# Post-norm vision transformer block: patch embedding, masked attention, top-2 expert mixture

A Trainium2 kernel in raw Bass, and a series of changes to it. Each change is traced through the code, then its result is given.

The kernel handles 576 tokens as two halves of 288, each half being four tiles of 72 tokens (two images). Every engine has its own instruction queue, and counted semaphores order the queues. The tensor engine embeds patches, forms scores, values, router logits and expert products in the eight banks of `banks`; the scalar engine does the exponentials, squares, ReLUs and several copies out of PSUM; the vector engine does reductions, top-2 selection and gating. The transposed gates `gT` are spread over all 128 partitions into `gb`, whose rows scale the hidden rows `hid` before the second expert matmul. Banks are reused many times, and `experts_in` runs two pairs ahead of the ReLUs through the four banks of `p_hid`.

## The reference

~~~python
import numpy as np
import jax
import jax.numpy as jnp
def _softmax(x, axis=-1):
    return jax.nn.softmax(x, axis=axis)
def _gelu(x):
    return jax.nn.gelu(x, approximate=True)
def _silu(x):
    return jax.nn.silu(x)
def _sigmoid(x):
    return jax.nn.sigmoid(x)
def _layernorm(x, axis=-1, eps=1e-05):
    m = jnp.mean(x, axis=axis, keepdims=True)
    v = jnp.var(x, axis=axis, keepdims=True)
    return (x - m) / jnp.sqrt(v + eps)
def _scatter_add(tgt, idx, src, axis=0):
    return tgt.at[idx].add(src)
def _segment_sum(src, seg, n):
    return jax.ops.segment_sum(src, seg, n)
kernel_name = 'mk_vit_tower_postln_d1_tok_img256_r4_776b69'
def setup_inputs(seed: int=0):
    np.random.seed(seed)
    _w = jnp.asarray
    def _rec_inputs():
        import jax
        import jax.numpy as jnp
        _rk = jax.random.key(seed)
        x = -0.00016672 + 0.999947 * jax.random.normal(jax.random.fold_in(_rk, 1), (16, 3, 96, 96), jnp.float32)
        return x
    x = _rec_inputs()
    def _L0_tok_setup():
        import jax, jax.numpy as jnp
        import numpy as np
        PATCH = 16
        key = jax.random.key(seed)
        k1, k2, k3 = jax.random.split(key, 3)
        B, C, H, Wd = (64, 3, 96, 96)
        E = 64
        pdim = PATCH * PATCH * C
        x = jax.random.normal(k1, (B, C, H, Wd), dtype=jnp.float32)
        W = jax.random.normal(k2, (E, pdim), dtype=jnp.float32) * pdim ** (-0.5)
        b = jax.random.normal(k3, (E,), dtype=jnp.float32) * 0.01
        return {'x': x, 'W': W, 'b': b}
    _L0_tok_all = _L0_tok_setup()
    _L0_tok_in = {k: v for k, v in _L0_tok_all.items() if k in ('W', 'b')}
    del _L0_tok_all
    def _L0_attn_setup():
        import jax, jax.numpy as jnp
        import numpy as np
        import math
        B, N, D = (4, 1024, 64)
        key = jax.random.key(seed)
        k0, k1, k2, k3 = jax.random.split(key, 4)
        bound = math.sqrt(6.0 / D)
        return {'x': jax.random.normal(k0, (B, N, D), dtype=jnp.float32), 'Wq': jax.random.uniform(k1, (D, D), dtype=jnp.float32, minval=-bound, maxval=bound), 'Wk': jax.random.uniform(k2, (D, D), dtype=jnp.float32, minval=-bound, maxval=bound), 'Wv': jax.random.uniform(k3, (D, D), dtype=jnp.float32, minval=-bound, maxval=bound)}
    _L0_attn_all = _L0_attn_setup()
    _L0_attn_in = {k: v for k, v in _L0_attn_all.items() if k in ('Wq', 'Wk', 'Wv')}
    del _L0_attn_all
    def _L0_ffn_setup():
        import jax, jax.numpy as jnp
        import numpy as np
        B, S, H, F, E, K = (8, 1024, 64, 128, 16, 2)
        EPS = 1e-05
        key = jax.random.key(seed)
        ks = jax.random.split(key, 9)
        sc = 0.02
        return {'x': jax.random.normal(ks[0], (B, S, H), dtype=jnp.float32), 'gate_w': jax.random.normal(ks[1], (H, E), dtype=jnp.float32) * sc, 'gate_b': jnp.zeros((E,), dtype=jnp.float32), 'w1': jax.random.normal(ks[2], (E, H, F), dtype=jnp.float32) * sc, 'b1': jnp.zeros((E, F), dtype=jnp.float32), 'w2': jax.random.normal(ks[3], (E, F, H), dtype=jnp.float32) * sc, 'b2': jnp.zeros((E, H), dtype=jnp.float32), 'gamma': jnp.ones((H,), dtype=jnp.float32), 'beta': jnp.zeros((H,), dtype=jnp.float32)}
    _L0_ffn_all = _L0_ffn_setup()
    _L0_ffn_in = {k: v for k, v in _L0_ffn_all.items() if k in ('gate_w', 'gate_b', 'w1', 'b1', 'w2', 'b2', 'gamma', 'beta')}
    del _L0_ffn_all
    return {'x': x, 'L0_tok_W': _L0_tok_in['W'], 'L0_tok_b': _L0_tok_in['b'], 'L0_attn_Wq': _L0_attn_in['Wq'], 'L0_attn_Wk': _L0_attn_in['Wk'], 'L0_attn_Wv': _L0_attn_in['Wv'], 'L0_ffn_gate_w': _L0_ffn_in['gate_w'], 'L0_ffn_gate_b': _L0_ffn_in['gate_b'], 'L0_ffn_w1': _L0_ffn_in['w1'], 'L0_ffn_b1': _L0_ffn_in['b1'], 'L0_ffn_w2': _L0_ffn_in['w2'], 'L0_ffn_b2': _L0_ffn_in['b2'], 'L0_ffn_gamma': _L0_ffn_in['gamma'], 'L0_ffn_beta': _L0_ffn_in['beta']}
def reference(x, L0_tok_W, L0_tok_b, L0_attn_Wq, L0_attn_Wk, L0_attn_Wv, L0_ffn_gate_w, L0_ffn_gate_b, L0_ffn_w1, L0_ffn_b1, L0_ffn_w2, L0_ffn_b2, L0_ffn_gamma, L0_ffn_beta):
    import jax
    import jax.numpy as jnp
    def _L0_tok_ref(x, W, b):
        import jax, jax.numpy as jnp
        import numpy as np
        PATCH = 16
        B, C, H, Wd = x.shape
        p = PATCH
        nH, nW = (H // p, Wd // p)
        patches = x.reshape(B, C, nH, p, nW, p)
        patches = patches.transpose(0, 2, 4, 1, 3, 5)
        patches = patches.reshape(B, nH * nW, C * p * p)
        return jnp.einsum('bnk,ek->bne', patches, W) + b
    def _L0_attn_ref(x, Wq, Wk, Wv):
        import jax, jax.numpy as jnp
        import numpy as np
        import math
        B, N, D = (4, 1024, 64)
        q = x @ Wq.T
        k = x @ Wk.T
        v = x @ Wv.T
        n = x.shape[1]
        d_k = x.shape[2]
        mask = jnp.triu(jnp.ones((n, n), dtype=x.dtype), k=1)
        scale = jnp.asarray(1.0 / math.sqrt(d_k), dtype=x.dtype)
        s = (jnp.einsum('bnd,bmd->bnm', q, k) - (1.0 - mask) * 10000000000.0) * scale
        s = jax.nn.softmax(s, axis=1)
        return jnp.einsum('bnm,bmd->bnd', s, v)
    def _L0_ffn_ref(x, gate_w, gate_b, w1, b1, w2, b2, gamma, beta):
        import jax, jax.numpy as jnp
        import numpy as np
        B, S, H, F, E, K = (8, 1024, 64, 128, 16, 2)
        EPS = 1e-05
        gate_logits = x @ gate_w + gate_b
        topk_vals, topk_idx = jax.lax.top_k(gate_logits, K)
        topk_w = jax.nn.softmax(topk_vals, axis=-1)
        h = jax.nn.relu(jnp.einsum('bsh,ehf->bsef', x, w1) + b1)
        expert_out = jnp.einsum('bsef,efh->bseh', h, w2) + b2
        sel = jnp.take_along_axis(expert_out, topk_idx[:, :, :, None], axis=2)
        moe = jnp.sum(topk_w[..., None] * sel, axis=2)
        y = x + moe
        mu = jnp.mean(y, axis=-1, keepdims=True)
        var = jnp.var(y, axis=-1, keepdims=True)
        return (y - mu) / jnp.sqrt(var + EPS) * gamma + beta
    h = _L0_tok_ref(x, L0_tok_W, L0_tok_b)
    h = _layernorm(h + _L0_attn_ref(h, L0_attn_Wq, L0_attn_Wk, L0_attn_Wv), axis=-1)
    h = _layernorm(h + _L0_ffn_ref(h, L0_ffn_gate_w, L0_ffn_gate_b, L0_ffn_w1, L0_ffn_b1, L0_ffn_w2, L0_ffn_b2, L0_ffn_gamma, L0_ffn_beta), axis=-1)
    return h
_drawn_inputs = setup_inputs
def setup_inputs(seed=0):
    import zlib
    import numpy as np
    out = dict(_drawn_inputs(seed))
    spreads = {'L0_ffn_gate_b': (0.0, 0.1),
     'L0_ffn_b1': (0.0, 0.8),
     'L0_ffn_b2': (0.0, 0.284),
     'L0_ffn_gamma': (1.0, 0.2),
     'L0_ffn_beta': (0.0, 0.1)}
    factors = {'L0_tok_b': 3.612, 'L0_ffn_w1': 7.205, 'L0_ffn_w2': 5.336}
    for name, (base, spread) in spreads.items():
        noise = np.random.default_rng([zlib.crc32(name.encode()), seed]).standard_normal(out[name].shape)
        drawn = base * np.exp(spread * noise) if base else spread * noise
        out[name] = jnp.asarray(drawn.astype(out[name].dtype))
    for name, factor in factors.items():
        out[name] = (out[name] * factor).astype(out[name].dtype)
    return out
~~~

## The kernel

This version passes the check below.

~~~python
from contextlib import ExitStack
import concourse.bass as bass
from concourse import mybir
F32 = mybir.dt.float32
BF16 = mybir.dt.bfloat16
U32 = mybir.dt.uint32
ALU = mybir.AluOpType
ACT = mybir.ActivationFunctionType
AX_X = mybir.AxisListType.X
PATCH = 16
TOPK = 2
EPS = 1e-5
MASKED = -1.0e10
OTHER_IMAGE = -1.0e30
FAR = 4096.0
TABLES = "natural_log_exp_and_others"
WARM = 8
def vit_tower(nc: bass.Bass, x_kt, tokw, small, w1, w2b1, out):
    P, HALVES, CH, HT = x_kt.shape
    D = small.shape[0]
    PAIRS, F = w1.shape[1], w1.shape[2]
    E = 2 * PAIRS
    N = out.shape[1]
    TT = 2 * N
    NT = HT // TT
    SCALE = float(D) ** -0.5
    RING = 2
    assert P == 2 * D == F and NT * TT == HT and out.shape[0] * N == HALVES * HT and CH % 2 == 0
    with ExitStack() as ctx:
        def sb(name, shape, dt=F32):
            return ctx.enter_context(nc.sbuf_tensor(name, shape, dt))
        def sem(name):
            return ctx.enter_context(nc.semaphore(name))
        def bc(ap, shape):
            return ap.to_broadcast(shape)
        xk = sb("xk", [P, HALVES, CH, HT])
        tokwb_sb = sb("tokwb_sb", [P, CH * D + 1])
        tokw_sb = tokwb_sb[:, 0:CH * D].rearrange("p (c d) -> p c d", c=CH)
        tok_b = tokwb_sb[:, CH * D:CH * D + 1]
        small_sb = sb("small_sb", [D, small.shape[1]])
        w1_sb = sb("w1_sb", [P, PAIRS, F])
        w2b1_sb = sb("w2b1_sb", [F, E * D + E])
        w2_sb = w2b1_sb[:, 0:E * D].rearrange("f (e d) -> f e d", e=E)
        b1_sb = w2b1_sb[:, E * D:E * D + E]
        wq, wk, wv = (small_sb[:, D * k:D * (k + 1)] for k in range(3))
        o = 3 * D
        b2 = small_sb[0:E, o:o + D]
        o += D
        gate_w = small_sb[:, o:o + E]
        o += E
        gamma, beta = (small_sb[:, o + k:o + k + 1] for k in range(2))
        gate_b = small_sb[0:E, o + 2:o + 3]
        steps = sb("steps", [1, P])
        minus = sb("minus", [1, P])
        minus2 = sb("minus2", [1, P])
        ones = sb("ones", [1, P])
        first = sb("first", [1, TT])
        second = sb("second", [1, TT])
        first_far = sb("first_far", [1, TT])
        second_far = sb("second_far", [1, TT])
        ident = sb("ident", [TT, TT])
        cen2 = sb("cen2", [P, D])
        mask = sb("mask", [TT, TT])
        other = sb("other", [TT, TT])
        iota_e = sb("iota_e", [TT, E])
        eps_t = sb("eps_t", [TT, 1])
        zeros = sb("zeros", [P, 512], BF16)
        gcen = sb("gcen", [D, D])
        a2 = sb("a2", [P, 2, D])
        wv2 = sb("wv2", [P, D])
        cgc2 = sb("cgc2", [P, D])
        rows = sb("rows", [TT, D + E])
        betac, gbias = rows[:, 0:D], rows[:, D:D + E]
        hT = sb("hT", [P, HALVES, HT])
        tT = sb("tT", [P, HALVES, HT])
        nsmax = sb("nsmax", [TT, HALVES, NT])
        e_sb = sb("e_sb", [TT, HALVES, NT, TT])
        ssum = sb("ssum", [TT, HALVES, NT])
        srec = sb("srec", [TT, HALVES, NT])
        vs = sb("vs", [TT, HALVES, NT, D])
        sq = sb("sq", [TT, HALVES, 3, NT, D])
        var = sb("var", [TT, HALVES, 3, NT])
        lnv = sb("lnv", [TT, HALVES, 3, NT])
        rstd = sb("rstd", [TT, HALVES, 3, NT])
        y1d = sb("y1d", [TT, HALVES, NT, 2, D])
        yb = sb("yb", [TT, HALVES, NT, D])
        y1T = sb("y1T", [P, HALVES, HT])
        lg = sb("lg", [TT, HALVES, NT, E])
        top = sb("top", [TT, HALVES, NT, 8])
        topi = sb("topi", [TT, HALVES, NT, 8], U32)
        gd = sb("gd", [TT, HALVES, NT])
        gw = sb("gw", [TT, HALVES, NT, TOPK])
        gden = sb("gden", [TT, HALVES, NT])
        hot = sb("hot", [TT, HALVES, NT, TOPK, E])
        g = sb("g", [TT, HALVES, NT, E])
        gT = sb("gT", [E, HALVES, HT])
        gb = sb("gb", [P, HALVES, E, HT])
        hid = sb("hid", [F, HALVES, E, HT])
        moe = sb("moe", [P, HALVES, HT])
        y3 = sb("y3", [TT, HALVES, NT, D])
        fin = sb("fin", [TT, HALVES, NT, D])
        gates = nc.dram_tensor("gates", (HALVES, E, HT), F32, kind="Internal").ap()
        banks = ctx.enter_context(nc.psum_tensor("banks", [P, 8, 512], F32))
        def tiles(bank, width):
            return banks[0:TT, bank, 0:NT * width].rearrange("p (t d) -> p t d", t=NT)
        p_h = [banks[:, b, 0:HT] for b in (0, 4)]
        p_t = [banks[:, b, 0:HT] for b in (1, 5)]
        p_s = [tiles(b, TT) for b in (2, 6)]
        p_v = [tiles(b, D) for b in (3, 7)]
        p_y = [tiles(b, D) for b in (0, 4)]
        p_yT = [banks[:, b, 0:HT] for b in (1, 5)]
        p_lg = [tiles(b, E) for b in (2, 6)]
        p_gT = [banks[0:E, b, 0:HT] for b in (5, 7)]
        p_hid = banks[:, 0:4, 0:HT]
        p_moe = [banks[:, b, 0:HT] for b in (5, 6)]
        p_c = [tiles(b, D) for b in (4, 5)]
        p_cg = [tiles(b, D) for b in (7, 4)]
        p_a, p_wv, p_cgc = banks[:, 5, 0:D], banks[:, 6, 0:D], banks[:, 7, 0:D]
        p_rows = banks[0:TT, 7, D:2 * D + E]
        p_apart, p_iota = banks[0:TT, 6, D:D + TT], banks[0:TT, 6, D + TT:D + TT + E]
        p_apart2 = banks[:, 6, D + TT + E:2 * D + TT + E]
        X_PARTS = tuple((c, c + 2) for c in range(0, CH, 2))
        x_in = [[sem(f"x_in{h}{c}") for c in range(len(X_PARTS))] for h in range(HALVES)]
        tokw_in, small_in, w1_in, w2_in = (sem(n) for n in ("tokw_in", "small_in", "w1_in", "w2_in"))
        zeros_ready, eps_ready = sem("zeros_ready"), sem("eps_ready")
        steps_ready, rows_ready, apart_psum, other_ready = (
            sem(n) for n in ("steps_ready", "rows_ready", "apart_psum", "other_ready"))
        cen_ready, ident_ready, iota_ready, below_ready, mask_ready, gcen_ready = (
            sem(n) for n in ("cen_ready", "ident_ready", "iota_ready", "below_ready", "mask_ready", "gcen_ready"))
        a_psum, wv_psum, late_psum = sem("a_psum"), sem("wv_psum"), sem("late_psum")
        a_ready, wv_ready, late_ready = sem("a_ready"), sem("wv_ready"), sem("late_ready")
        h_psum, h_ready, t_psum, t_ready = sem("h_psum"), sem("h_ready"), sem("t_psum"), sem("t_ready")
        s_psum, smax_ready, e_ready, srec_ready = sem("s_psum"), sem("smax_ready"), sem("e_ready"), sem("srec_ready")
        v_psum, vs_ready, y_psum = sem("v_psum"), sem("vs_ready"), sem("y_psum")
        sq_ready = [sem(f"sq_ready{k}") for k in range(3)]
        var_ready = [sem(f"var_ready{k}") for k in range(3)]
        ln_ready = [sem(f"ln_ready{k}") for k in range(3)]
        rstd_ready = [sem(f"rstd_ready{k}") for k in range(3)]
        y1_ready, yb_ready, yT_psum, yT_ready = sem("y1_ready"), sem("yb_ready"), sem("yT_psum"), sem("yT_ready")
        lg_psum, lg_ready, top_ready, topi_ready = sem("lg_psum"), sem("lg_ready"), sem("top_ready"), sem("topi_ready")
        gd_ready, ge_ready, gden_ready, gw0_ready, gw_ready = (
            sem(n) for n in ("gd_ready", "ge_ready", "gden_ready", "gw0_ready", "gw_ready"))
        hot_ready, hotw_ready, g_ready, gT_psum, gT_ready = (
            sem(n) for n in ("hot_ready", "hotw_ready", "g_ready", "gT_psum", "gT_ready"))
        BCASTS = (0, 2, 4, 8, 12, E)
        gates_stored = [sem(f"gates_stored{h}") for h in range(HALVES)]
        gb_in = [[sem(f"gb_in{h}_{k}") for k in range(len(BCASTS) - 1)] for h in range(HALVES)]
        hid_psum, hid_relu, hid_ready = sem("hid_psum"), sem("hid_relu"), sem("hid_ready")
        moe_psum, moe_ready, c_psum, cg_psum = sem("moe_psum"), sem("moe_ready"), sem("c_psum"), sem("cg_psum")
        y3_ready, fin_ready, out_done = sem("y3_ready"), sem("fin_ready"), sem("out_done")
        out_v = out.rearrange("b n d -> (b n) d").rearrange("(h t p) d -> h p t d", h=HALVES, t=NT)
        block = ctx.enter_context(nc.Block())
        @block.sync
        def _(sp):
            sp.dma_start(tokwb_sb[:, :], tokw).then_inc(tokw_in, 16)
            for h in range(HALVES):
                for j, (c0, c1) in enumerate(X_PARTS):
                    sp.dma_start(xk[:, h, c0:c1, :], x_kt[:, h, c0:c1, :]).then_inc(x_in[h][j], 16)
            sp.dma_start(w1_sb[:, :, :], w1).then_inc(w1_in, 16)
            sp.dma_start(w2b1_sb[:, :], w2b1).then_inc(w2_in, 16)
            for h in range(HALVES):
                sp.wait_ge(gT_ready, h + 1)
                sp.dma_start(gates[h], gT[:, h, :]).then_inc(gates_stored[h], 16)
                sp.wait_ge(gates_stored[h], 16)
                for k, (e0, e1) in enumerate(zip(BCASTS, BCASTS[1:])):
                    sp.dma_start(gb[:, h, e0:e1, :].rearrange("p e n -> p (e n)"),
                                 gates[h, e0:e1, :].rearrange("e n -> (e n)").partition_broadcast(P)
                                 ).then_inc(gb_in[h][k], 16)
            for h in range(HALVES):
                sp.wait_ge(fin_ready, h + 1)
                sp.dma_start(out_v[h], fin[:, h, :, :]).then_inc(out_done, 16)
            sp.wait_ge(out_done, 16 * HALVES)
        @block.scalar
        def _(act):
            def tokens(h):
                act.wait_ge(h_psum, h + 1)
                nc.scalar.activation(hT[:, h, :], p_h[h], ACT.Identity, bias=tok_b).then_inc(h_ready, 1)
            def exps(h):
                act.wait_ge(smax_ready, h + 1)
                for t in range(NT):
                    nc.scalar.activation(e_sb[:, h, t, :], p_s[h][:, t, :], ACT.Exp, bias=nsmax[:, h, t:t + 1],
                                         accum_out=ssum[:, h, t:t + 1]).then_inc(e_ready, 1)
            def squares(h, k, src):
                nc.scalar.activation(sq[:, h, k, :, :], src, ACT.Square, scale=D ** -0.5).then_inc(sq_ready[k], 1)
            def inverse_deviation(h, k):
                act.wait_ge(var_ready[k], h + 1)
                nc.scalar.activation(lnv[:, h, k, :], var[:, h, k, :], ACT.Ln, bias=eps_t[:, :]).then_inc(ln_ready[k], 1)
                act.wait_ge(ln_ready[k], h + 1)
                nc.scalar.activation(rstd[:, h, k, :], lnv[:, h, k, :], ACT.Exp, scale=-0.5).then_inc(rstd_ready[k], 1)
            def yT_copy(h):
                act.wait_ge(yT_psum, h + 1)
                nc.scalar.copy(y1T[:, h, :], p_yT[h]).then_inc(yT_ready, 1)
            def gate_exp(h):
                act.wait_ge(gd_ready, h + 1)
                nc.scalar.activation(gw[:, h, :, 1], gd[:, h, :], ACT.Exp).then_inc(ge_ready, 1)
            def gT_copy(h):
                act.wait_ge(gT_psum, h + 1)
                nc.scalar.copy(gT[:, h, :], p_gT[h]).then_inc(gT_ready, 1)
            def relu(h, e):
                act.wait_ge(hid_psum, h * PAIRS + e // 2 + 1)
                nc.scalar.activation(hid[:, h, e, :], p_hid[:, e % 4, :], ACT.Relu,
                                     bias=b1_sb[:, e:e + 1]).then_inc(hid_relu, 1)
            def moe_copy(h):
                act.wait_ge(moe_psum, h + 1)
                nc.scalar.copy(moe[D:P, h, :], p_moe[h][D:P, :]).then_inc(moe_ready, 1)
            def norm1(h):
                act.wait_ge(y_psum, h + 1)
                squares(h, 0, p_y[h])
                inverse_deviation(h, 0)
            def norm2(h):
                act.wait_ge(c_psum, h + 1)
                squares(h, 1, p_c[h])
                inverse_deviation(h, 1)
            def norm3(h):
                act.wait_ge(y3_ready, h + 1)
                squares(h, 2, y3[:, h, :, :])
                inverse_deviation(h, 2)
            act.dma_start(small_sb[:, :], small).then_inc(small_in, 16)
            nc.scalar.preload_act_table_set(TABLES)
            act.wait_ge(a_psum, 1)
            nc.scalar.activation(a2[:, :, :], bc(p_a.unsqueeze(1), [P, 2, D]), ACT.Copy, scale=SCALE).then_inc(a_ready, 1)
            act.wait_ge(tokw_in, 16)
            tokens(0)
            exps(0)
            tokens(1)
            act.wait_ge(eps_ready, 1)
            norm1(0)
            yT_copy(0)
            exps(1)
            gate_exp(0)
            act.wait_ge(w2_in, 16)
            relu(0, 0)
            relu(0, 1)
            relu(0, 2)
            gT_copy(0)
            norm1(1)
            relu(0, 3)
            yT_copy(1)
            for e in range(4, E):
                relu(0, e)
                if e == 8:
                    gate_exp(1)
            gT_copy(1)
            for e in range(E):
                relu(1, e)
            moe_copy(0)
            norm2(0)
            norm3(0)
            moe_copy(1)
            norm2(1)
            norm3(1)
        @block.vector
        def _(dve):
            def t_copy(h):
                dve.wait_ge(t_psum, h + 1)
                nc.vector.tensor_copy(tT[:, h, :], p_t[h]).then_inc(t_ready, 1)
            def softmax_max(h):
                dve.wait_ge(s_psum, h + 1)
                nc.vector.tensor_reduce(nsmax[:, h, :], p_s[h], AX_X, ALU.max, negate=True).then_inc(smax_ready, 1)
            def values(h):
                dve.wait_ge(e_ready, NT * (h + 1))
                nc.vector.reciprocal(srec[:, h, :], ssum[:, h, :]).then_inc(srec_ready, 1)
                dve.wait_ge(srec_ready, h + 1)
                dve.wait_ge(v_psum, h + 1)
                nc.vector.tensor_tensor(vs[:, h, :, :], p_v[h], bc(srec[:, h, :].unsqueeze(2), [TT, NT, D]),
                                        ALU.mult).then_inc(vs_ready, 1)
            def variance(h, k):
                dve.wait_ge(sq_ready[k], h + 1)
                nc.vector.tensor_reduce(var[:, h, k, :], sq[:, h, k, :, :], AX_X, ALU.add).then_inc(var_ready[k], 1)
            def norm1_out(h):
                dve.wait_ge(rstd_ready[0], h + 1)
                shape = [TT, NT, 2, D]
                nc.vector.tensor_tensor(y1d[:, h, :, :, :], bc(p_y[h].unsqueeze(2), shape),
                                        bc(rstd[:, h, 0, :].unsqueeze(2).unsqueeze(3), shape),
                                        ALU.mult).then_inc(y1_ready, 1)
            def y1_beta(h):
                dve.wait_ge(y1_ready, h + 1)
                nc.vector.tensor_tensor(yb[:, h, :, :], y1d[:, h, :, 0, :], bc(betac.unsqueeze(1), [TT, NT, D]),
                                        ALU.add).then_inc(yb_ready, 1)
            def gates_top(h):
                dve.wait_ge(lg_psum, h + 1)
                nc.vector.tensor_tensor(lg[:, h, :, :], p_lg[h], bc(gbias.unsqueeze(1), [TT, NT, E]),
                                        ALU.add).then_inc(lg_ready, 1)
                dve.wait_ge(lg_ready, h + 1)
                for t in range(NT):
                    nc.vector.max(top[:, h, t, :], lg[:, h, t, :]).then_inc(top_ready, 1)
                dve.wait_ge(top_ready, NT * (h + 1))
                nc.vector.tensor_tensor(gd[:, h, :], top[:, h, :, 1], top[:, h, :, 0], ALU.subtract).then_inc(gd_ready, 1)
                for t in range(NT):
                    nc.vector.max_index(topi[:, h, t, :], top[:, h, t, :], lg[:, h, t, :]).then_inc(topi_ready, 1)
            def gates_out(h):
                shape = [TT, NT, TOPK, E]
                dve.wait_ge(ge_ready, h + 1)
                nc.vector.tensor_scalar(gden[:, h, :], gw[:, h, :, 1], 1.0, None, ALU.add).then_inc(gden_ready, 1)
                dve.wait_ge(topi_ready, NT * (h + 1))
                nc.vector.tensor_tensor(hot[:, h, :, :, :], bc(iota_e[:, :].unsqueeze(1).unsqueeze(1), shape),
                                        bc(topi[:, h, :, 0:TOPK].unsqueeze(3), shape),
                                        ALU.is_equal).then_inc(hot_ready, 1)
                dve.wait_ge(gden_ready, h + 1)
                nc.vector.reciprocal(gw[:, h, :, 0], gden[:, h, :]).then_inc(gw0_ready, 1)
                dve.wait_ge(gw0_ready, h + 1)
                nc.vector.tensor_tensor(gw[:, h, :, 1], gw[:, h, :, 1], gw[:, h, :, 0], ALU.mult).then_inc(gw_ready, 1)
                dve.wait_ge(gw_ready, h + 1)
                dve.wait_ge(hot_ready, h + 1)
                nc.vector.tensor_tensor(hot[:, h, :, :, :], hot[:, h, :, :, :],
                                        bc(gw[:, h, :, :].unsqueeze(3), shape), ALU.mult).then_inc(hotw_ready, 1)
                dve.wait_ge(hotw_ready, h + 1)
                nc.vector.tensor_tensor(g[:, h, :, :], hot[:, h, :, 0, :], hot[:, h, :, 1, :],
                                        ALU.add).then_inc(g_ready, 1)
            def gate_hidden(h, e):
                dve.wait_ge(hid_relu, h * E + e + 1)
                if e in BCASTS:
                    dve.wait_ge(gb_in[h][BCASTS.index(e)], 16)
                nc.vector.tensor_tensor(hid[:, h, e, :], hid[:, h, e, :], gb[:, h, e, :], ALU.mult).then_inc(hid_ready, 1)
            def norm2_out(h):
                dve.wait_ge(rstd_ready[1], h + 1)
                dve.wait_ge(cg_psum, h + 1)
                dve.wait_ge(yb_ready, h + 1)
                for t in range(NT):
                    ins = nc.vector.scalar_tensor_tensor(out=y3[:, h, t, :], in0=p_cg[h][:, t, :],
                                                         scalar=rstd[:, h, 1, t:t + 1], in1=yb[:, h, t, :],
                                                         op0=ALU.mult, op1=ALU.add)
                ins.then_inc(y3_ready, 1)
            def norm3_out(h):
                dve.wait_ge(rstd_ready[2], h + 1)
                nc.vector.tensor_tensor(fin[:, h, :, :], y3[:, h, :, :],
                                        bc(rstd[:, h, 2, :].unsqueeze(2), [TT, NT, D]), ALU.mult).then_inc(fin_ready, 1)
            def moe_add(h):
                dve.wait_ge(moe_psum, h + 1)
                nc.vector.tensor_tensor(moe[0:D, h, :], p_moe[h][0:D, :], y1T[0:D, h, :], ALU.add).then_inc(moe_ready, 1)
            nc.vector.memset(zeros[:, :], 0.0).then_inc(zeros_ready, 1)
            nc.vector.memset(steps[:, 0:1], 0.0).then_inc(steps_ready, 1)
            nc.vector.memset(ones[:, :], 1.0).then_inc(rows_ready, 1)
            nc.vector.memset(first[:, 0:N], 1.0).then_inc(rows_ready, 1)
            nc.vector.memset(first[:, N:TT], 0.0).then_inc(rows_ready, 1)
            nc.vector.memset(second[:, 0:N], 0.0).then_inc(rows_ready, 1)
            nc.vector.memset(second[:, N:TT], 1.0).then_inc(rows_ready, 1)
            nc.vector.memset(first_far[:, 0:N], FAR).then_inc(rows_ready, 1)
            nc.vector.memset(first_far[:, N:TT], 0.0).then_inc(rows_ready, 1)
            nc.vector.memset(second_far[:, 0:N], 0.0).then_inc(rows_ready, 1)
            nc.vector.memset(second_far[:, N:TT], FAR).then_inc(rows_ready, 1)
            nc.vector.memset(eps_t[:, :], EPS).then_inc(eps_ready, 1)
            for k in range(7):
                n = 1 << k
                dve.wait_ge(steps_ready, k + 1)
                nc.vector.tensor_scalar(steps[:, n:2 * n], steps[:, 0:n], float(n), None, ALU.add).then_inc(steps_ready, 1)
            dve.wait_ge(steps_ready, 8)
            nc.vector.tensor_scalar(minus[:, :], steps[:, :], -1.0, None, ALU.mult).then_inc(rows_ready, 1)
            nc.vector.tensor_scalar(minus2[:, :].rearrange("o (a d) -> o a d", a=2),
                                    bc(steps[:, 0:D].unsqueeze(1), [1, 2, D]), -1.0, None,
                                    ALU.mult).then_inc(rows_ready, 1)
            dve.wait_ge(apart_psum, 1)
            nc.vector.tensor_scalar(cen2[:, :], p_apart2, 0.0, -1.0 / D, ALU.is_equal, ALU.add).then_inc(cen_ready, 1)
            nc.vector.tensor_scalar(ident[:, :], p_apart, 0.0, None, ALU.is_equal).then_inc(ident_ready, 1)
            nc.vector.tensor_scalar(other[:, :], p_apart, FAR / 2, OTHER_IMAGE, ALU.is_ge, ALU.mult).then_inc(other_ready, 1)
            nc.vector.tensor_scalar(mask[:, :], p_apart, 0.0, MASKED * SCALE, ALU.is_ge, ALU.mult).then_inc(below_ready, 1)
            nc.vector.tensor_copy(iota_e[:, :], p_iota).then_inc(iota_ready, 1)
            dve.wait_ge(other_ready, 1)
            dve.wait_ge(below_ready, 1)
            nc.vector.tensor_tensor(mask[:, :], mask[:, :], other[:, :], ALU.add).then_inc(mask_ready, 1)
            dve.wait_ge(small_in, 16)
            dve.wait_ge(cen_ready, 1)
            nc.vector.tensor_scalar(gcen[:, :], cen2[0:D, :], gamma, None, ALU.mult).then_inc(gcen_ready, 1)
            dve.wait_ge(wv_psum, 1)
            nc.vector.tensor_copy(wv2[:, :], p_wv).then_inc(wv_ready, 1)
            t_copy(0)
            softmax_max(0)
            values(0)
            dve.wait_ge(late_psum, 1)
            nc.vector.tensor_copy(cgc2[:, :], p_cgc).then_inc(late_ready, 1)
            nc.vector.tensor_copy(rows[:, :], p_rows).then_inc(late_ready, 1)
            t_copy(1)
            variance(0, 0)
            softmax_max(1)
            norm1_out(0)
            dve.wait_ge(iota_ready, 1)
            dve.wait_ge(late_ready, 2)
            gates_top(0)
            gates_out(0)
            values(1)
            variance(1, 0)
            norm1_out(1)
            y1_beta(0)
            for e in range(2):
                gate_hidden(0, e)
            gates_top(1)
            gate_hidden(0, 2)
            gates_out(1)
            for e in range(3, E):
                gate_hidden(0, e)
            y1_beta(1)
            for e in range(E):
                gate_hidden(1, e)
                if e == 3:
                    moe_add(0)
                if e == 5:
                    variance(0, 1)
                if e == 7:
                    norm2_out(0)
                if e == 9:
                    variance(0, 2)
                if e == 11:
                    norm3_out(0)
            moe_add(1)
            variance(1, 1)
            norm2_out(1)
            variance(1, 2)
            norm3_out(1)
        @block.tensor
        def _(pe):
            def embed(h, j):
                pe.wait_ge(x_in[h][j], 16)
                for c in range(*X_PARTS[j]):
                    half = slice(D * (c % 2), D * (c % 2 + 1))
                    mm = nc.tensor.matmul(p_h[h][half, :], tokw_sb[:, c, :], xk[:, h, c, :],
                                          start=(c < 2), stop=(c >= CH - 2))
                if j == len(X_PARTS) - 1:
                    mm.then_inc(h_psum, 1)
            def mask_scores(h):
                nc.tensor.matmul(p_s[h], ident[:, :], bc(mask[:, :].unsqueeze(1), [TT, NT, TT]),
                                 start=True, stop=False, skip_group_check=True)
            def project(h):
                pe.wait_ge(h_ready, h + 1)
                nc.tensor.matmul(p_t[h], a2[:, :, :].rearrange("p a d -> p (a d)"), hT[:, h, :],
                                 start=True, stop=True).then_inc(t_psum, 1)
            def scores(h):
                pe.wait_ge(t_ready, h + 1)
                for t in range(NT):
                    cols = slice(TT * t, TT * (t + 1))
                    mm = nc.tensor.matmul(p_s[h][:, t, :], hT[:, h, cols], tT[:, h, cols],
                                          start=False, stop=True, skip_group_check=True)
                mm.then_inc(s_psum, 1)
            def value_rows(h):
                for t in range(NT):
                    mm = nc.tensor.matmul(p_v[h][:, t, :], hT[:, h, TT * t:TT * (t + 1)], wv2[:, :],
                                          start=True, stop=True)
                mm.then_inc(v_psum, 1)
            def residual(h):
                for t in range(NT):
                    nc.tensor.matmul(p_y[h][:, t, :], hT[:, h, TT * t:TT * (t + 1)], cen2[:, :],
                                     start=(t == 0), stop=False, skip_group_check=True)
            def attend(h):
                pe.wait_ge(vs_ready, h + 1)
                for t in range(NT):
                    mm = nc.tensor.matmul(p_y[h][:, t, :], e_sb[:, h, t, :], vs[:, h, t, :],
                                          start=False, stop=True, skip_group_check=True)
                mm.then_inc(y_psum, 1)
            def y1_transpose(h):
                pe.wait_ge(y1_ready, h + 1)
                for t in range(NT):
                    mm = nc.tensor.transpose(p_yT[h][:, TT * t:TT * (t + 1)],
                                             y1d[:, h, t, :, :].rearrange("p a d -> p (a d)"), ident[:, :])
                mm.then_inc(yT_psum, 1)
            def logits(h):
                pe.wait_ge(yT_ready, h + 1)
                for t in range(NT):
                    mm = nc.tensor.matmul(p_lg[h][:, t, :], y1T[0:D, h, TT * t:TT * (t + 1)], gate_w, start=True, stop=True)
                mm.then_inc(lg_psum, 1)
            def gates_transpose(h):
                pe.wait_ge(g_ready, h + 1)
                for t in range(NT):
                    mm = nc.tensor.transpose(p_gT[h][:, TT * t:TT * (t + 1)], g[:, h, t, :], ident[:, :])
                mm.then_inc(gT_psum, 1)
            def experts_in(h, p):
                i = h * PAIRS + p
                if i >= RING:
                    pe.wait_ge(hid_relu, 2 * (i - RING + 1))
                for r in range(2):
                    rows = slice(D * r, D * (r + 1))
                    mm = nc.tensor.matmul(p_hid[:, (2 * p + r) % 4, :], w1_sb[rows, p, :], y1T[rows, h, :],
                                          start=True, stop=True)
                mm.then_inc(hid_psum, 1)
            def experts_out(h, p):
                pe.wait_ge(hid_ready, h * E + 2 * p + 2)
                for r in range(2):
                    e = 2 * p + r
                    mm = nc.tensor.matmul(p_moe[h][D * r:D * (r + 1), :], w2_sb[:, e, :], hid[:, h, e, :],
                                          start=(p == 0 and r == 1), stop=(p == PAIRS - 1))
                if p == PAIRS - 1:
                    mm.then_inc(moe_psum, 1)
            def experts_bias(h):
                pe.wait_ge(gT_ready, h + 1)
                nc.tensor.matmul(p_moe[h][0:D, :], b2, gT[:, h, :], start=True, stop=False)
            def combine(h):
                pe.wait_ge(moe_ready, 2 * (h + 1))
                for dst, cen, done in ((p_c[h], cen2, c_psum), (p_cg[h], cgc2, cg_psum)):
                    for t in range(NT):
                        mm = nc.tensor.matmul(dst[:, t, :], moe[:, h, TT * t:TT * (t + 1)], cen[:, :],
                                              start=True, stop=True)
                    mm.then_inc(done, 1)
            def keep_warm(n, bank):
                for _ in range(n):
                    nc.tensor.matmul(banks[:, bank, :], zeros[:, 0:P], zeros[:, :], start=True, stop=True)
            pe.wait_ge(zeros_ready, 1)
            keep_warm(8, 4)
            pe.wait_ge(small_in, 16)
            for r in range(2):
                mm = nc.tensor.matmul(p_a[D * r:D * (r + 1), :], wq, wk, start=True, stop=True)
            mm.then_inc(a_psum, 1)
            pe.wait_ge(tokw_in, 16)
            embed(0, 0)
            embed(0, 1)
            pe.wait_ge(steps_ready, 8)
            pe.wait_ge(rows_ready, 11)
            for k, (rows, cols) in enumerate(((ones, steps), (minus, ones), (first, second_far), (second, first_far))):
                nc.tensor.matmul(p_apart, rows[:, 0:TT], cols[:, 0:TT], start=(k == 0), stop=(k == 3))
            nc.tensor.matmul(p_iota, ones[:, 0:TT], steps[:, 0:E], start=True, stop=True)
            nc.tensor.matmul(p_apart2, ones[:, :], steps[:, 0:D], start=True, stop=False)
            nc.tensor.matmul(p_apart2, minus2[:, :], ones[:, 0:D], start=False, stop=True).then_inc(apart_psum, 1)
            embed(0, 2)
            keep_warm(1, 3)
            pe.wait_ge(cen_ready, 1)
            pe.wait_ge(mask_ready, 1)
            for r in range(2):
                mm = nc.tensor.matmul(p_wv[D * r:D * (r + 1), :], wv, cen2[0:D, :], start=True, stop=True)
            mm.then_inc(wv_psum, 1)
            pe.wait_ge(a_ready, 1)
            project(0)
            mask_scores(0)
            pe.wait_ge(wv_ready, 1)
            value_rows(0)
            scores(0)
            residual(0)
            embed(1, 0)
            pe.wait_ge(gcen_ready, 1)
            for r in range(2):
                nc.tensor.matmul(p_cgc[D * r:D * (r + 1), :], cen2[0:D, :], gcen[:, :], start=True, stop=True)
            nc.tensor.matmul(p_rows[:, 0:D], bc(beta, [D, TT]), cen2[0:D, :], start=True, stop=True)
            nc.tensor.matmul(p_rows[:, D:D + E], bc(gate_b, [E, TT]), ident[0:E, 0:E], start=True,
                             stop=True).then_inc(late_psum, 1)
            embed(1, 1)
            embed(1, 2)
            mask_scores(1)
            attend(0)
            project(1)
            pe.wait_ge(late_ready, 2)
            value_rows(1)
            scores(1)
            residual(1)
            keep_warm(2, 1)
            y1_transpose(0)
            keep_warm(2, 5)
            logits(0)
            pe.wait_ge(w1_in, 16)
            experts_in(0, 0)
            pe.wait_ge(lg_ready, 1)
            experts_in(0, 1)
            keep_warm(6, 5)
            gates_transpose(0)
            experts_in(0, 2)
            attend(1)
            experts_in(0, 3)
            pe.wait_ge(gT_ready, 1)
            keep_warm(2, 5)
            y1_transpose(1)
            experts_in(0, 4)
            logits(1)
            for p in range(5, PAIRS):
                experts_in(0, p)
            pe.wait_ge(w2_in, 16)
            experts_bias(0)
            experts_out(0, 0)
            gates_transpose(1)
            for p in range(PAIRS):
                experts_in(1, p)
                if p + 1 < PAIRS:
                    experts_out(0, p + 1)
            experts_bias(1)
            experts_out(1, 0)
            combine(0)
            for p in range(1, PAIRS):
                experts_out(1, p)
            pe.wait_ge(sq_ready[1], 1)
            combine(1)
def kernel(**inputs):
    import numpy as np
    import concourse.bacc as bacc
    from concourse.bass_utils import run_bass_kernel_spmd
    a = {k: np.asarray(v) for k, v in inputs.items()}
    x = a["x"]
    B, C, H, W = x.shape
    nh, nw = H // PATCH, W // PATCH
    D, K = a["L0_tok_W"].shape
    E, _, F = a["L0_ffn_w1"].shape
    tokens = B * nh * nw
    ch = K // 128
    xt = x.reshape(B, C, nh, PATCH, nw, PATCH).transpose(1, 3, 5, 0, 2, 4).reshape(ch, 128, 2, tokens // 2)
    gate_b = np.pad(a["L0_ffn_gate_b"], (0, D - E))
    b2 = np.pad(a["L0_ffn_b2"], ((0, D - E), (0, 0)))
    tokw = a["L0_tok_W"].T.reshape(ch, 128, D).transpose(1, 0, 2).reshape(128, ch * D)
    tok_b = np.pad(a["L0_tok_b"], (0, 128 - D))
    arrays = {
        "x_kt": xt.transpose(1, 2, 0, 3),
        "tokw": np.concatenate([tokw, tok_b[:, None]], axis=1),
        "small": np.concatenate([a["L0_attn_Wq"], a["L0_attn_Wk"], a["L0_attn_Wv"], b2, a["L0_ffn_gate_w"],
                                 a["L0_ffn_gamma"][:, None], a["L0_ffn_beta"][:, None], gate_b[:, None]], axis=1),
        "w1": a["L0_ffn_w1"].reshape(E // 2, 2, D, F).transpose(1, 2, 0, 3).reshape(2 * D, E // 2, F),
        "w2b1": np.concatenate([a["L0_ffn_w2"].transpose(1, 0, 2).reshape(F, E * D), a["L0_ffn_b1"].T], axis=1),
    }
    arrays = {k: np.ascontiguousarray(v) for k, v in arrays.items()}
    nc = bacc.Bacc("TRN2", target_bir_lowering=False, num_devices=1)
    args = [nc.dram_tensor(k, v.shape, mybir.dt.from_np(v.dtype), kind="ExternalInput").ap()
            for k, v in arrays.items()]
    out = nc.dram_tensor("out", (B, nh * nw, D), F32, kind="ExternalOutput").ap()
    vit_tower(nc, *args, out)
    r = run_bass_kernel_spmd(nc, [arrays], core_ids=[0])
    return r.results[0]["out"]
~~~

## The check

Each version is built for the chip and then run in the instruction-level simulator with its race detector on. The run must end, and the outputs must be finite and agree with the reference within bounds. A version can fail by a data race (a PSUM bank conflict among them), a semaphore race, a deadlock, NaN or inf, wrong values, a read of memory that it has not written, or a refusal by the build. The simulator fills memory that was never written with NaN and refuses most reads of bytes that still belong to an earlier tile.

## Change 1, to the kernel above

~~~diff
--- before.py
+++ after.py
@@ -99,7 +99,6 @@
         moe = sb("moe", [P, HALVES, HT])
         y3 = sb("y3", [TT, HALVES, NT, D])
         fin = sb("fin", [TT, HALVES, NT, D])
-        gates = nc.dram_tensor("gates", (HALVES, E, HT), F32, kind="Internal").ap()
         banks = ctx.enter_context(nc.psum_tensor("banks", [P, 8, 512], F32))
         def tiles(bank, width):
             return banks[0:TT, bank, 0:NT * width].rearrange("p (t d) -> p t d", t=NT)
@@ -142,9 +141,7 @@
             sem(n) for n in ("gd_ready", "ge_ready", "gden_ready", "gw0_ready", "gw_ready"))
         hot_ready, hotw_ready, g_ready, gT_psum, gT_ready = (
             sem(n) for n in ("hot_ready", "hotw_ready", "g_ready", "gT_psum", "gT_ready"))
-        BCASTS = (0, 2, 4, 8, 12, E)
-        gates_stored = [sem(f"gates_stored{h}") for h in range(HALVES)]
-        gb_in = [[sem(f"gb_in{h}_{k}") for k in range(len(BCASTS) - 1)] for h in range(HALVES)]
+        gb_in = [[sem(f"gb_in{h}_{e}") for e in range(E)] for h in range(HALVES)]
         hid_psum, hid_relu, hid_ready = sem("hid_psum"), sem("hid_relu"), sem("hid_ready")
         moe_psum, moe_ready, c_psum, cg_psum = sem("moe_psum"), sem("moe_ready"), sem("c_psum"), sem("cg_psum")
         y3_ready, fin_ready, out_done = sem("y3_ready"), sem("fin_ready"), sem("out_done")
@@ -160,12 +157,8 @@
             sp.dma_start(w2b1_sb[:, :], w2b1).then_inc(w2_in, 16)
             for h in range(HALVES):
                 sp.wait_ge(gT_ready, h + 1)
-                sp.dma_start(gates[h], gT[:, h, :]).then_inc(gates_stored[h], 16)
-                sp.wait_ge(gates_stored[h], 16)
-                for k, (e0, e1) in enumerate(zip(BCASTS, BCASTS[1:])):
-                    sp.dma_start(gb[:, h, e0:e1, :].rearrange("p e n -> p (e n)"),
-                                 gates[h, e0:e1, :].rearrange("e n -> (e n)").partition_broadcast(P)
-                                 ).then_inc(gb_in[h][k], 16)
+                for e in range(E):
+                    sp.dma_start(gb[:, h, e, :], bc(gT[e:e + 1, h, :].unsqueeze(1), [1, P, HT])).then_inc(gb_in[h][e], 16)
             for h in range(HALVES):
                 sp.wait_ge(fin_ready, h + 1)
                 sp.dma_start(out_v[h], fin[:, h, :, :]).then_inc(out_done, 16)
@@ -309,8 +302,7 @@
                                         ALU.add).then_inc(g_ready, 1)
             def gate_hidden(h, e):
                 dve.wait_ge(hid_relu, h * E + e + 1)
-                if e in BCASTS:
-                    dve.wait_ge(gb_in[h][BCASTS.index(e)], 16)
+                dve.wait_ge(gb_in[h][e], 16)
                 nc.vector.tensor_tensor(hid[:, h, e, :], hid[:, h, e, :], gb[:, h, e, :], ALU.mult).then_inc(hid_ready, 1)
             def norm2_out(h):
                 dve.wait_ge(rstd_ready[1], h + 1)
~~~

The change drops the `gates` DRAM tensor and fills each `gb[:, h, e, :]` by its own DMA straight from `gT`, with one `gb_in[h][e]` semaphore per half and expert. Two things are to be checked: whether the source `bc(gT[e:e+1, h, :].unsqueeze(1), [1, P, HT])` delivers expert `e`'s row to all `P` partitions, and whether `gate_hidden` waits for exactly the row of `gb` it reads.

`gT[e:e + 1, h, :]` is one partition of `HT` = 288 values. `unsqueeze(1)` and `bc` make it [1, 128, 288] with step 0 in the middle dimension. The destination `gb[:, h, e, :]` is 128 partitions by 288, so each side counts 36,864 elements in the same order. The Trainium skill's DMA page takes an SBUF partition from dim 0 alone and allows a source to repeat as a broadcast. Dim 0 stays on partition `e`, so repeat `p` of that row lands in partition `p`. `sp.wait_ge(gT_ready, h + 1)` stands before the 16 DMAs of a half, and `gT_copy(h)` posts that count after writing `gT[:, h, :]`.

`gate_hidden(h, e)` reads `hid[:, h, e, :]` and `gb[:, h, e, :]`. The ReLUs post `hid_relu` once each in order of `e`, so `h * E + e + 1` covers the first operand. Each of the 32 semaphores `gb_in[h][e]` receives 16 from one DMA only, and the wait asks for 16, so it passes when that row has landed in full.

Verdict: it passes the check.

Result: the version passed the check.

## Change 2, on top of change 1

~~~diff
--- before.py
+++ after.py
@@ -109,7 +109,7 @@
         p_y = [tiles(b, D) for b in (0, 4)]
         p_yT = [banks[:, b, 0:HT] for b in (1, 5)]
         p_lg = [tiles(b, E) for b in (2, 6)]
-        p_gT = [banks[0:E, b, 0:HT] for b in (5, 7)]
+        p_gT = banks[0:E, 7, 0:HT]
         p_hid = banks[:, 0:4, 0:HT]
         p_moe = [banks[:, b, 0:HT] for b in (5, 6)]
         p_c = [tiles(b, D) for b in (4, 5)]
@@ -188,7 +188,7 @@
                 nc.scalar.activation(gw[:, h, :, 1], gd[:, h, :], ACT.Exp).then_inc(ge_ready, 1)
             def gT_copy(h):
                 act.wait_ge(gT_psum, h + 1)
-                nc.scalar.copy(gT[:, h, :], p_gT[h]).then_inc(gT_ready, 1)
+                nc.scalar.copy(gT[:, h, :], p_gT).then_inc(gT_ready, 1)
             def relu(h, e):
                 act.wait_ge(hid_psum, h * PAIRS + e // 2 + 1)
                 nc.scalar.activation(hid[:, h, e, :], p_hid[:, e % 4, :], ACT.Relu,
@@ -233,7 +233,8 @@
                 relu(0, e)
                 if e == 8:
                     gate_exp(1)
-            gT_copy(1)
+                if e == 11:
+                    gT_copy(1)
             for e in range(E):
                 relu(1, e)
             moe_copy(0)
@@ -450,8 +451,10 @@
                 mm.then_inc(lg_psum, 1)
             def gates_transpose(h):
                 pe.wait_ge(g_ready, h + 1)
-                for t in range(NT):
-                    mm = nc.tensor.transpose(p_gT[h][:, TT * t:TT * (t + 1)], g[:, h, t, :], ident[:, :])
+                if h:
+                    pe.wait_ge(gT_ready, h)
+                for t in range(NT):
+                    mm = nc.tensor.transpose(p_gT[:, TT * t:TT * (t + 1)], g[:, h, t, :], ident[:, :])
                 mm.then_inc(gT_psum, 1)
             def experts_in(h, p):
                 i = h * PAIRS + p
@@ -542,7 +545,6 @@
             experts_in(0, 2)
             attend(1)
             experts_in(0, 3)
-            pe.wait_ge(gT_ready, 1)
             keep_warm(2, 5)
             y1_transpose(1)
             experts_in(0, 4)
@@ -551,12 +553,11 @@
                 experts_in(0, p)
             pe.wait_ge(w2_in, 16)
             experts_bias(0)
-            experts_out(0, 0)
-            gates_transpose(1)
             for p in range(PAIRS):
                 experts_in(1, p)
-                if p + 1 < PAIRS:
-                    experts_out(0, p + 1)
+                experts_out(0, p)
+                if p == 0:
+                    gates_transpose(1)
             experts_bias(1)
             experts_out(1, 0)
             combine(0)
~~~

The change puts `p_gT` in bank 7 for both halves, makes `gates_transpose(1)` wait on `gT_ready`, and moves `gates_transpose(1)` after `experts_in(1, 0)` and `gT_copy(1)` after `relu(0, 11)`. Two things are to be checked: whether `values(1)` has read `p_v[1]` before `gates_transpose(0)` writes bank 7, and whether the tensor queue reaches `gates_transpose(1)` without any `relu` queued behind `gT_copy(1)`.

`value_rows(1)` writes `p_v[1]`, 72 partitions by 256 columns of bank 7, and `values(1)` reads it on the vector queue. There `values(1)` stands after `gates_out(0)`, whose last instruction posts `g_ready` 1. `gates_transpose(0)` waits for that count alone, since `if h:` skips its `gT_ready` wait, and then writes partitions 0-15, columns 0-287 of bank 7. `attend(1)`, which waits for `vs_ready` 2, stands behind it on the tensor queue. Write and read are therefore unordered: the transposes can replace values not yet read, and the Trainium skill's PSUM page makes the shared bank and quadrant a collision.

Twelve ReLUs precede `gT_copy(1)`, which waits for `gT_psum` 2. `experts_in(1, 0)` has `i` = 8 and needs `hid_relu` 14, while `gates_transpose(1)` stands behind it and `relu(0, 12)` behind the copy. That circle is a second fault, met later: `relu(0, 11)` needs `experts_in(0, 5)`, which follows `attend(1)` and hence `values(1)`. The race on bank 7 comes first.

Verdict: it fails with a data race.

Result: the version failed with a data race.

~~~text
PsumBankConflict: PSUM bank conflict (core 0): DVE READ(banks) and the earlier PE WRITE(banks) both use PSUM bank 7, partitions 0-31, and nothing orders them: the earlier instruction is PE instruction #94 and engine DVE is only synchronized with PE instructions through #80. Two engines may not access one 2048-byte PSUM bank within the same 32-partition quadrant at the same time, reads included and whether or not their bytes overlap (here partitions 0-15 on PE and 0-71 on DVE): the bank is one single-ported RAM per partition and the hardware does not arbitrate. On trn2 the NEFF runs to completion and NRT reports TRAINIUM_NC_ERROR_TYPE_PSUM_COLLISION (NRT_EXEC_COMPLETED_WITH_ERR, code 1004), a colliding read can return corrupted data and a colliding Activation or DVE write is mostly dropped; measured for every pairing of a PE write, an Activation read or write and a DVE read or write in one block, clean across quadrants and across banks. Order the two with a semaphore wait, or put them on different banks. (neuron-cc's scheduler fences such pairs, in a pass concourse does not run; Tile serializes the accesses to each PSUM bank.)
[cut]
~~~

## Change 3, on top of change 1

~~~diff
--- before.py
+++ after.py
@@ -233,7 +233,8 @@
                 relu(0, e)
                 if e == 8:
                     gate_exp(1)
-            gT_copy(1)
+                if e == 11:
+                    gT_copy(1)
             for e in range(E):
                 relu(1, e)
             moe_copy(0)
@@ -551,12 +552,11 @@
                 experts_in(0, p)
             pe.wait_ge(w2_in, 16)
             experts_bias(0)
-            experts_out(0, 0)
-            gates_transpose(1)
             for p in range(PAIRS):
                 experts_in(1, p)
-                if p + 1 < PAIRS:
-                    experts_out(0, p + 1)
+                experts_out(0, p)
+                if p == 0:
+                    gates_transpose(1)
             experts_bias(1)
             experts_out(1, 0)
             combine(0)
~~~

The change moves `gT_copy(1)` to follow `relu(0, 11)`, pairs `experts_in(1, p)` with `experts_out(0, p)`, and issues `gates_transpose(1)` after the first such pair. Two things are to be checked: whether each `experts_out(0, p)` waits on a `hid_ready` count that covers the `hid` slices it reads, and whether the `hid_relu` count awaited by `experts_in(1, 0)` is reached by `relu` calls ahead of `gT_copy(1)`.

`gate_hidden(0, e)` posts `hid_ready` once per call, and the vector queue issues the calls in order of `e`, with `gates_top(1)` and `gates_out(1)` between some of them. `experts_out(0, p)` reads `hid` slices `2 * p` and `2 * p + 1` after waiting for `2 * p + 2`. The first pair waits for 2 and the last for 16, so every slice is covered and this place holds.

`experts_in(1, 0)` has `i = h * PAIRS + p` = 8, so it waits for `hid_relu` 2 * (8 - 2 + 1) = 14. On the scalar queue `relu(0, 0)` to `relu(0, 11)` give 12, and next comes `gT_copy(1)`, which waits for `gT_psum` 2. `gates_transpose(0)` has posted 1. The second increment belongs to `gates_transpose(1)`, behind `experts_in(1, 0)` and `experts_out(0, 0)` on the tensor queue. `relu(0, 12)` and `relu(0, 13)`, which would bring 14, stand behind `gT_copy(1)`. The Trainium skill's PSUM page makes ScalarE a strict FIFO and keeps matmuls in program order, so each queue waits for the other for ever.

Verdict: it deadlocks.

Result: the version deadlocked.

~~~text
DeadlockException: Deadlock detected!
simulate(): machine quiescent with 52 timeline(s) still parked — deadlock:
  core 0 I-170: parked on SemWait { wait: SyncWait { sync_type: semaphore, id: 167, ant_name: Some("gT_psum"), wait_mode: sem_ge_imm, wait_value: Some(2), wait_reg: None }, receive_overhead_ns: 8 }
  core 0 I-172: parked on DeviceAcquire { device: Engine { engine: Activation, component: WAIT_STAGE }, role: OTHER, parts: DeviceParts { mask: 65535, mode: 0 } }
  core 0 I-174: parked on DeviceAcquire { device: Engine { engine: Activation, component: WAIT_STAGE }, role: OTHER, parts: DeviceParts { mask: 65535, mode: 0 } }
  core 0 I-176: parked on DeviceAcquire { device: Engine { engine: Activation, component: WAIT_STAGE }, role: OTHER, parts: DeviceParts { mask: 65535, mode: 0 } }
[cut]
~~~
